# A change to a kernel

A Trainium2 kernel in raw Bass. Each change is traced through the code before it is run; then its result is given, and at the end why.

## The inputs

The reference program's inputs, by name, type and shape:

~~~text
x: float32 [2, 2048, 512]
ctx_1024: float32 [2, 128, 512]
mask_Bx1x1xS2_ik0: int32 [2, 1, 1, 128]
mask_1x1xSxS2_ik0: int32 [1, 1, 2048, 128]
g_xattn: float32 [1]
g_ffn: float32 [1]
L0_xattn_Wq: float32 [512, 512]
L0_xattn_bq: float32 [512]
L0_xattn_Wk: float32 [512, 512]
L0_xattn_bk: float32 [512]
L0_xattn_Wv: float32 [512, 512]
L0_xattn_bv: float32 [512]
L0_ffn_router: float32 [512, 8]
L0_ffn_experts_gate: float32 [8, 512, 256]
L0_ffn_experts_up: float32 [8, 512, 256]
L0_ffn_experts_down: float32 [8, 256, 512]
L0_ffn_shared_gate: float32 [512, 512]
L0_ffn_shared_up: float32 [512, 512]
L0_ffn_shared_down: float32 [512, 512]
~~~

## The kernel

This version passes the check below. Parts that the changes do not touch are left out, as marked.

~~~python
from contextlib import ExitStack
import concourse.bass as bass
import numpy as np
from concourse import mybir
F32, F16 = mybir.dt.float32, mybir.dt.float16
I32, U32 = mybir.dt.int32, mybir.dt.uint32
ALU = mybir.AluOpType
ACT = mybir.ActivationFunctionType
AX = mybir.AxisListType
P = 128
B, S, E = 2, 2048, 512
T = 128
H, D = 16, 32
NX, DX, DS, TOP = 8, 256, 512, 2
TOK = B * S
NT = TOK // P
EC = E // P
HG = H // EC
# ... lines 19 to 24 stand in the diff
X_SCALE = 1024.0
W_TOP = 16384.0
H_TOP = 16384.0
TINY = 2.0 ** -100
SMALL = 2.0 ** -40
LO_UP = 2048.0
EXPONENT = 0x7F800000
def build(nc, x, ctx_t, pad, sub, gates, wq_t, wk_t, wv_t, bq, bk, bv, router, w_gu, w_down, s_gu, s_down, out):
    x_tiles = x.rearrange("b (j p) d -> (b j) p d", p=P)
    out_tiles = out.rearrange("b (j p) d -> (b j) p d", p=P)
    sub_tiles = sub.rearrange("a b (j p) t -> (a b j) p t", p=P)
    HALF = NT // B
# ... lines 37 to 43 stand in the diff
            return ctx.enter_context(nc.sbuf_tensor(name, shape, dt))
        def sems(names):
            return [ctx.enter_context(nc.semaphore(n)) for n in names.split()]
        bank = [ctx.enter_context(nc.psum_tensor(f"bank{i}", [P, 512], F32)) for i in range(8)]
        SPREAD_COLS = 24
        CH = 2048
        XD = DX // P * E
        SD = DS // P * E
        EXPERT_CHUNKS, DOWN_CHUNKS = NX * EC * 2 * DX // CH, NX * XD // CH
        SHARED_AT = (EXPERT_CHUNKS + 1) * 2 * CH
        SDOWN_AT = SHARED_AT + 4 * CH
        weights = sb("weights", [P, (SDOWN_AT + 3 * SD) // 2])
        gu = weights[:, :].bitcast(F16)
        def slot(i):
            return weights[:, i * CH:(i + 1) * CH]
        def raw(i):
            return weights[:, bass.ds((i + 1) * CH, CH)]
        def halves(i):
            return [gu[:, bass.ds((2 * i + k) * CH, CH)] for k in range(2)]
        def shared_halves(i):
            return [gu[:, SHARED_AT + (2 * i + k) * CH:SHARED_AT + (2 * i + k + 1) * CH] for k in range(2)]
        swd = gu[:, SDOWN_AT:SDOWN_AT + 3 * SD].rearrange("p (a n) -> p a n", a=3)
        wq_raw, sd_raw = slot(EXPERT_CHUNKS), slot(2)
        ident = sb("ident", [P, P])
        ident16 = sb("ident16", [P, P], F16)
        before = sb("before", [P, P], F16)
        ones = sb("ones", [P, P], F16)
        pad_raw = sb("pad_raw", [P, B, T], I32)
        pad_bias = sb("pad_bias", [P, B, T])
        pad_keep = sb("pad_keep", [P, B, T])
        gate_raw = sb("gate_raw", [P, 2])
        gate = sb("gate", [P, 2])
        bq_s = sb("bq_s", [P, EC])
        bk_s = sb("bk_s", [P, EC])
        router_s = sb("router_s", [P, EC, NX])
        router_w = sb("router_w", [P, 2, EC, NX], F16)
        half_power = sb("half_power", [P, 1])
        peak = sb("peak", [P, P])
        peak_all = sb("peak_all", [P, SPREAD_COLS])
        peak_top = sb("peak_top", [P, 1])
        peak_diag = sb("peak_diag", [P, P])
        ones_f = sb("ones_f", [P, P])
        w_scale = sb("w_scale", [P, 6])
        w_back = sb("w_back", [P, 6])
        h_scale = sb("h_scale", [P, 1])
        half_back = sb("half_back", [P, 1])
        f_back = sb("f_back", [P, 1])
        expert_no = sb("expert_no", [P, NX])
        region_at = sb("region_at", [P, NX])
        token_no = sb("token_no", [P, HALF, B], I32)
        step_at = sb("step_at", [P, NT])
        upto_e = sb("upto_e", [P, NX, NX])
        slot_no = sb("slot_no", [P, SLOTS])
        zeros_i = sb("zeros_i", [P, LISTS // P], I32)
        seen = sb("seen", [P, NX], F16)
        prob_all = sb("prob_all", [P, NT * TOP])
        row_list = sb("row_list", [P, NT * TOP])
        row_all = sb("row_all", [P, NT * TOP], U32)
        slot_row = sb("slot_row", [P, SLOTS], I32)
        slot_expert = sb("slot_expert", [P, SLOTS], I32)
        ARENA = 23 * 1024
        arena = sb("arena", [P, ARENA])
        top = [0]
        def carve(cols):
            top[0] += cols
            assert top[0] <= ARENA, top[0]
            return arena[:, top[0] - cols:top[0]]
        wq = carve(EC * E).bitcast(F16).rearrange("p (a n) -> p a n", a=2)
        k_t = carve(B * EC * T).rearrange("p (c b t) -> p c b t", b=B, c=EC)
        vaug = carve(B * H * (D + 1)).rearrange("p (b h d) -> p b h d", b=B, h=H)
        score = [carve(H * T) for _ in range(2)]
        wk_s = score[0].rearrange("p (c n) -> p c n", c=EC)
        wv_s = score[1].rearrange("p (c n) -> p c n", c=EC)
        probs_t = [carve(HG * T) for _ in range(2)]
        x_in = [carve(E) for _ in range(2)]
        DOWN_END = (DOWN_CHUNKS + 1) * CH
        assert top[0] >= DOWN_END
        xn = [carve(E) for _ in range(2)]
        x_res = [carve(E) for _ in range(2)]
        x_halves = carve(E).bitcast(F16)
        x_hi, x_lo = x_halves[:, 0:E], x_halves[:, E:2 * E]
        q_t = [carve(E) for _ in range(2)]
        attn = carve(E)
        x1 = [carve(E) for _ in range(2)]
        xn2 = [carve(E) for _ in range(2)]
        MIXED_END = top[0]
        bv_s = attn
        ctx_s = arena[:, MIXED_END - 2 * E:MIXED_END].rearrange("p (c n) -> p c n", c=EC)
        x2t = [carve(E).bitcast(F16) for _ in range(2)]
        s_x1, s_t, s_base = carve(E), carve(DS), carve(E)
        s_h_hi, s_h_lo = carve(DS // 2).bitcast(F16), carve(DS // 2).bitcast(F16)
        sub_raw = carve(T).bitcast(I32)
        sub_bias = carve(T)
        mask_bias = [carve(T) for _ in range(2)]
        peaks_of = [carve(H) for _ in range(2)]
        peaks_neg = carve(HG)
        stats = [carve(6) for _ in range(2)]
        stats2 = [carve(6) for _ in range(2)]
        mv, mv2 = [carve(2) for _ in range(2)], [carve(2) for _ in range(2)]
        norm, norm2 = [carve(3) for _ in range(2)], [carve(3) for _ in range(2)]
        inv_sum = carve(H)
        logit_top, logit_neg = carve(1), carve(1)
        r_exp, r_sum, r_inv, r_prob, r_top = carve(NX), carve(1), carve(1), carve(NX), carve(NX)
        r_idx = carve(NX).bitcast(U32)
        r_idxf = carve(TOP)
        first = [carve(NX) for _ in range(2)]
        second = [carve(NX) for _ in range(2)]
        chosen = [carve(NX // 2).bitcast(F16) for _ in range(2)]
        at_row = carve(NX)
        junk = [carve(NX) for _ in range(2)]
        row_f = carve(TOP)
        LAST_LISTS = 8
        row_i = [carve(TOP).bitcast(U32) for _ in range(2 + LAST_LISTS)]
        tok_i = [carve(1).bitcast(I32) for _ in range(2 + LAST_LISTS)]
        reached = carve(NX * NT)
        n_tiles, upto, ahead = carve(NX), carve(NX), carve(NX)
        below = carve(NX * NX)
        passed = carve(SLOTS * NX)
        passed_n = carve(SLOTS * NX)
        expert_f, row_sf = carve(SLOTS), carve(SLOTS)
        later = carve(NT * TOP * (NX - 1))
        row_slots = carve(NT * TOP)
        top[0] = 0
        down = carve(DOWN_END).bitcast(F16)
        def by_expert(w):
            return w.rearrange("p (x n) -> p x n", n=XD)
        def down_raw(i):
            if i in (0, 3):
                return slot(EXPERT_CHUNKS)
            at = {1: DOWN_CHUNKS, 2: DOWN_CHUNKS - 1}[i] * CH
            return arena[:, at:at + CH]
        def down_halves(i):
            by_half = down[:, 2 * i * CH:2 * (i + 1) * CH].rearrange("p (x a n) -> p x a n", a=2, n=XD)
            return by_half[:, :, 0], by_half[:, :, 1]
        id_in = [carve(1).bitcast(I32) for _ in range(4)]
        xg = [carve(E) for _ in range(4)]
        g_hi = [carve(E // 2).bitcast(F16) for _ in range(2)]
        g_lo = [carve(E // 2).bitcast(F16) for _ in range(2)]
        g_act = [carve(DX) for _ in range(2)]
        g_h = [carve(DX) for _ in range(2)]
        g_h_hi = [carve(DX // 2).bitcast(F16) for _ in range(2)]
        g_h_lo = [carve(DX // 2).bitcast(F16) for _ in range(2)]
        g_top = carve(1)
        g_size = [carve(1) for _ in range(4)]
        g_scale = [carve(1) for _ in range(2)]
        g_ht = carve(DX).bitcast(F16)
        g_y = [carve(E) for _ in range(2)]
        assert top[0] <= MIXED_END
        top[0] = MIXED_END
        f_x = [carve(E).bitcast(F16) for _ in range(2)]
        f_x1 = [[carve(E) for _ in range(B)] for _ in range(2)]
        f_idx = [carve(B * TOP).bitcast(U32) for _ in range(2)]
        f_act = [carve(DS) for _ in range(2)]
        f_h = [carve(DS) for _ in range(2)]
        f_h_hi = [carve(DS // 2).bitcast(F16) for _ in range(2)]
        f_h_lo = [carve(DS // 2).bitcast(F16) for _ in range(2)]
        def row_at(i):
            return weights[:, i * E:(i + 1) * E]
        f_y = [[[row_at(4 * u + 2 * b + k) for k in range(TOP)] for b in range(B)] for u in range(2)]
        f_out = [[row_at(8 + 2 * u + b) for b in range(B)] for u in range(2)]
        small_in, kv_in, v_in, wq_in = sems("small_in kv_in v_in wq_in")
        shared_in, sdown_in, down_peak_in = sems("shared_in0 shared_in1"), *sems("sdown_in down_peak_in")
        expert_in, down_in = sems("expert_in0 expert_in1 expert_in2"), sems("down_in0 down_in1 down_in2 down_in3")
        x_here, res_here, xn2_out, x1_out, rows_out = (
            sems(f"{n}0 {n}1") for n in ("x_here", "res_here", "xn2_out", "x1_out", "rows_out"))
        x2t_out, s_x1_here, s_base_out, sp_passed = sems("x2t_out s_x1_here s_base_out sp_passed")
        sub_here, list_zero = sems("sub_here list_zero")
        id_here, xg_here = (sems(f"{n}0 {n}1 {n}2 {n}3") for n in ("id_here", "xg_here"))
        y_out = sems("y_out0 y_out1")
        f_x_here, f_x1_here, f_y_here, f_out_done = (sems(f"{n}0 {n}1") for n in ("f_x_here", "f_x1_here", "f_y_here", "f_out_done"))
        dve_passed, pool_passed, peak_step, peak_read = sems("dve_passed pool_passed peak_step peak_read")
        const_set, pool_set, peak_set, peak_moved, diag_ready, scale_set, prep_hi, prep_lo, kv_mm, kv_set, gate_set, router_hi, router_lo = sems(
            "const_set pool_set peak_set peak_moved diag_ready scale_set prep_hi prep_lo kv_mm kv_set gate_set router_hi router_lo")
        ln1_stats, ln1_mv, ln1_eps, ln1_std, ln1_norm, xn_ready = sems("ln1_stats ln1_mv ln1_eps ln1_std ln1_norm xn_ready")
        xt_done, hi_ready, lo_ready, q_done, q_ready = sems("xt_done hi_ready lo_ready q_done q_ready")
        sub_set, mask_half, mask_set = sems("sub_set mask_half mask_set")
        s_done, max_done, shift_done, exp_done, pt_done, pt_ready, av_done, neg_done = sems(
            "s_done max_done shift_done exp_done pt_done pt_ready av_done neg_done")
        inv_done, attn_done = sems("inv_done0 inv_done1"), sems("attn_done0 attn_done1")
        x1_ready, ln2_stats, ln2_mv, ln2_eps, ln2_std, xn2_ready = sems(
            "x1_ready ln2_stats ln2_mv ln2_eps ln2_std xn2_ready")
        x2t_done, x2t_hi_ready, x2t_ready, logits_done, logit_max, logit_shift, r_exp_done, r_inv_done, r_top_done = sems(
            "x2t_done x2t_hi_ready x2t_ready logits_done logit_max logit_shift r_exp_done r_inv_done r_top_done")
        r_idx_done, first_done, chosen_done, rank_done, at_row_done, row_f_done, row_ready, tok_ready, seen_done, seen_zero = sems(
            "r_idx_done first_done chosen_done rank_done at_row_done row_f_done row_ready tok_ready seen_done seen_zero")
# ... lines 229 to 237 left out
        def live(n, total):
            return not isinstance(n, int) or 0 <= n < total
        def need(eng, sem, value):
            if not isinstance(value, int) or value > 0:
                eng.wait_ge(sem, value)
        def hold(eng, passed_by, *waits):
            for sem, value in waits:
                need(eng, sem, value)
            if not all(isinstance(value, int) for _, value in waits):
# ... lines 247 to 261 left out
        def group(n, k, of=EC):
# ... lines 263 to 292 left out
        def list_at(n, u):
            return 2 + n - (NT - LAST_LISTS) if isinstance(n, int) and n >= NT - LAST_LISTS else u
# ... lines 295 to 307 left out
        def _(sp):
# ... lines 309 to 314 left out
            def body(J, v):
                n, j, u = tile(J, v, LX1 + 1)
                if live(n, NT):
                    sp.wait_ge(x1_ready, n + 1)
                    sp.dma_start(x1_dram[bass.ds(j * P + u * S, P), :], x1[u]).then_inc(x1_out[u], 16)
                n, j, u = tile(J, v, LX2 + 1)
                if live(n, NT):
                    sp.wait_ge(xn2_ready, n + 1)
                    sp.dma_start(xn_dram[bass.ds(j * P + u * S, P), :], xn2[u]).then_inc(xn2_out[u], 16)
                    if u == 0:
                        sp.wait_ge(x2t_ready, n + 1)
                        sp.dma_start(xt_dram[bass.ds(j, 1)].rearrange("a p d -> (a p) d"), x2t[u]).then_inc(x2t_out, 16)
                n, j, u = tile(J, v, 0)
                if live(n, NT):
                    need(sp, xn_ready, n - 1)
                    sp.dma_start(x_in[u], x_tiles[bass.ds(j + u * HALF, 1)].rearrange("a p d -> (a p) d")).then_inc(x_here[u], 16)
                    if u == 0:
                        need(sp, sub_set, j)
                        sp.dma_start(sub_raw, sub_tiles[bass.ds(j, 1)].rearrange("a p d -> (a p) d")).then_inc(sub_here, 16)
                n, j, u = tile(J, v, LX1 - 1)
                if live(n, NT):
                    need(sp, x1_ready, n - 1)
                    sp.dma_start(x_res[u], x_tiles[bass.ds(j + u * HALF, 1)].rearrange("a p d -> (a p) d")).then_inc(res_here[u], 16)
                n, j, u = tile(J, v, LB)
                if live(n, NT) and u == 1:
                    store_base(j)
                n, j, u = tile(J, v, LD - 1)
                if live(n, NT) and u == 1:
                    fetch_x1(j)
            def store_base(j):
                hold(sp, sp_passed, (s_base_done, j + 1))
                sp.dma_start(x1_dram[bass.ds(j * P + S, P), :], s_base).then_inc(s_base_out, 16)
            def fetch_x1(j):
                hold(sp, sp_passed, (x1_out[1], 16 * (j + 1)))
                hold(sp, sp_passed, (s_base_done, j))
                sp.dma_start(s_x1, x1_dram[bass.ds(j * P + S, P), :]).then_inc(s_x1_here, 16)
            def load_down(i):
                sp.dma_start(down_raw(i), down_src(i)).then_inc(down_in[i], 16)
            def beside(it):
                if it == 1:
                    sp.dma_start(wv_s, wv_t).then_inc(v_in, 16)
                if it == NT:
                    sp.wait_ge(prep_lo, EXPERT_LO + EXPERT_CHUNKS)
                    load_down(0)
            def store_x1(n):
                sp.wait_ge(x1_ready, n + 1)
                sp.dma_start(x1_dram[n // 2 * P + n % 2 * S:n // 2 * P + n % 2 * S + P, :], x1[n % 2]).then_inc(x1_out[n % 2], 16)
            def store_xn(n):
                sp.wait_ge(xn2_ready, n + 1)
                sp.dma_start(xn_dram[n // 2 * P + n % 2 * S:n // 2 * P + n % 2 * S + P, :], xn2[n % 2]).then_inc(xn2_out[n % 2], 16)
            pipeline(sp, body, NT, LAST, beside=beside, head=HEAD1)
            store_x1(N30)
            store_xn(N29)
            sp.wait_ge(av_done, EC * NT)
            load_down(1)
            load_down(2)
            sp.wait_ge(prep_lo, DOWN_LO + 1)
            load_down(3)
            store_xn(N30)
            store_x1(N31)
            sp.wait_ge(x2t_ready, N30 + 1)
            sp.dma_start(xt_dram[N30 // 2:N30 // 2 + 1].rearrange("a p d -> (a p) d"), x2t[0]).then_inc(x2t_out, 16)
            store_xn(N31)
            store_base(J27)
            fetch_x1(J29)
            sp.wait_ge(x2t_out, 16 * HALF)
            for u in range(2):
                sp.wait_ge(x1_out[u], 16 * HALF)
                sp.wait_ge(xn2_out[u], 16 * HALF)
                sp.wait_ge(rows_out[u], 16 * TOP * HALF)
            sp.wait_ge(plan_ready, 1)
            sp.drain().then_inc(pass1_over, 1)
            sp.wait_ge(pass1_over, 5)
            def body2(J, v):
                s, j, u = tile(J, v, 0, 4, SPAN2)
# ... lines 390 to 396 stand in the diff
                    sp.wait_ge(fu_done, FIRST + n - 1)
                    sp.dma_start(f_x[u], xt_dram[bass.ds(n, 1)].rearrange("a p d -> (a p) d")).then_inc(f_x_here[u], 16)
                n, j, u = tile(J, v, 1)
                if live(n, HALF):
                    need(sp, f_out_ready, B * (n - 1))
                    for b in range(B):
                        sp.dma_start(f_x1[u][b], x1_dram[bass.ds(n * P + b * S, P), :]).then_inc(f_x1_here[u], 16)
            def beside2(it):
                if it == 3:
                    store_base(J29)
                    fetch_x1(J31)
                if it == 7:
                    store_base(J31)
                if it == SLOTS:
                    sp.wait_ge(s_base_out, 16 * HALF)
                if it >= SLOTS:
                    body3((it - SLOTS) // 2, (it - SLOTS) % 2)
            pipeline(sp, body2, SLOTS, LAG2, SPAN2, beside=beside2)
            pipeline(sp, body3, HALF, LAG3, start=LAG2)
        @block.gpsimd
        def _(pool):
            g = nc.gpsimd
            g.memset(ident[:, :], 0.0).then_inc(pool_set, 1)
            g.memset(ones[:, :], 1.0).then_inc(pool_set, 1)
            g.memset(half_power[:, :], -0.5).then_inc(pool_set, 1)
            g.memset(zeros_i[:, :], 0).then_inc(pool_set, 1)
            g.memset(seen[:, :], 0.0).then_inc(seen_zero, 1)
# ... lines 424 to 430 stand in the diff
                            pattern=[[1, P]], channel_multiplier=-1).then_inc(const_set, 1)
            g.iota(expert_no[:, :], [[1, NX]], base=0, channel_multiplier=0, allow_small_or_imprecise_dtypes=True).then_inc(const_set, 1)
            g.iota(region_at[:, :], [[REGION, NX]], base=0, channel_multiplier=0, allow_small_or_imprecise_dtypes=True).then_inc(const_set, 1)
            g.iota(token_no[:, :, :], [[P, HALF], [S, B]], base=0, channel_multiplier=1).then_inc(const_set, 1)
            g.iota(step_at[:, :], [[P, NT]], base=0, channel_multiplier=0, allow_small_or_imprecise_dtypes=True).then_inc(const_set, 1)
            g.iota(slot_no[:, :], [[1, SLOTS]], base=0, channel_multiplier=0, allow_small_or_imprecise_dtypes=True).then_inc(const_set, 1)
            g.iota(upto_e[:, :, :], [[1, NX], [-1, NX]], base=0, channel_multiplier=0, allow_small_or_imprecise_dtypes=True).then_inc(const_set, 1)
            pool.wait_ge(small_in, 96)
            pool.wait_ge(const_set, 8)
            g.tensor_scalar(upto_e[:, :, :], upto_e[:, :, :], 0.0, None, ALU.is_ge).then_inc(const_set, 1)
            g.tensor_scalar(pad_bias[:, :, :], pad_raw[:, :, :], 0.0, MASKED, ALU.is_equal, ALU.mult).then_inc(const_set, 1)
# ... lines 442 to 456 stand in the diff
                g.tensor_scalar(norm2[u][:, 0:1], mv2[u][:, 1:2], EPS, None, ALU.add).then_inc(ln2_eps, 1)
                pool.wait_ge(ln2_eps, n + 1)
                g.tensor_tensor(norm2[u][:, 1:2], norm2[u][:, 0:1], half_power[:, :], ALU.pow).then_inc(ln2_std, 1)
            def body(J, v):
                def shift(k):
                    n, j, u = tile(J, v, LS)
                    if live(n, NT):
                        pool.wait_ge(max_done, group(n, k))
                        sc = score[u].rearrange("p (h t) -> p h t", h=H)[:, k * HG:(k + 1) * HG, :]
                        mx = peaks_of[u][:, k * HG:(k + 1) * HG].unsqueeze(2).to_broadcast([P, HG, T])
                        g.tensor_tensor(sc, sc, mx, ALU.subtract).then_inc(shift_done, 1)
                shift(0)
                n, j, u = tile(J, v, LS - 1)
                if live(n, NT):
                    if u == 0:
                        hold(pool, pool_passed, (sub_here, 16 * (j + 1)))
                        g.tensor_scalar(sub_bias, sub_raw, 0.0, MASKED, ALU.is_equal, ALU.mult).then_inc(sub_set, 1)
                    pool.wait_ge(sub_set, j + 1)
                    need(pool, max_done, group(n - 2, EC - 1))
                    g.tensor_tensor(mask_bias[u], sub_bias, pad_keep[:, u, :], ALU.mult).then_inc(mask_half, 1)
                shift(1)
                if live(n, NT):
                    pool.wait_ge(mask_half, n + 1)
                    g.tensor_tensor(mask_bias[u], mask_bias[u], pad_bias[:, u, :], ALU.add).then_inc(mask_set, 1)
                shift(2)
                n, j, u = tile(J, v, LX1)
                if live(n, NT):
                    second_norm(n, u)
                n, j, u = tile(J, v, 0)
                if live(n, NT):
                    hold(pool, pool_passed, (ln1_mv, n + 1))
                    g.tensor_scalar(norm[u][:, 0:1], mv[u][:, 1:2], EPS, None, ALU.add).then_inc(ln1_eps, 1)
                    pool.wait_ge(ln1_eps, n + 1)
                    g.tensor_tensor(norm[u][:, 1:2], norm[u][:, 0:1], half_power[:, :], ALU.pow).then_inc(ln1_std, 1)
                    hold(pool, pool_passed, (ln1_std, n + 1))
                    g.tensor_scalar(norm[u][:, 2:3], mv[u][:, 0:1], norm[u][:, 1:2], -1.0, ALU.mult, ALU.mult).then_inc(ln1_norm, 1)
                n, j, u = tile(J, v, LK)
                if live(n, NT):
                    rows_of(n, j, u)
            pipeline(pool, body, NT, LAST, head=HEAD1)
            second_norm(N31, 1)
            for n in (N28, N29, N30, N31):
                rows_of(n, n // 2, n % 2)
            g.drain().then_inc(pass1_over, 1)
            pool.wait_ge(pass1_over, 5)
            def body2(J, v):
                s, j, u = tile(J, v, 0, 4, SPAN2)
                if live(s, SLOTS):
                    hold(pool, pool_passed, (gt_done, s - 3), (id_here[u], 16 * (j + 1)))
                    g.indirect_dma_start(xg[u], None, xn_dram, bass.IndirectOffsetOnAxis(ap=id_in[u], axis=0)).then_inc(xg_here[u], 16)
            def body3(J, v):
                n, j, u = tile(J, v, 1)
                if live(n, HALF):
                    need(pool, f_y_here[u], 16 * B * TOP * j)
                    g.tensor_copy(f_idx[u], row_all[:, bass.ds(n * (B * TOP), B * TOP)]).then_inc(f_idx_ready, 1)
                    hold(pool, pool_passed, (f_idx_ready, n + 1), (f_out_ready, B * (n - 1)))
                    for b in range(B):
                        for k in range(TOP):
                            at = b * TOP + k
                            g.indirect_dma_start(f_y[u][b][k], None, y_dram,
                                                 bass.IndirectOffsetOnAxis(ap=f_idx[u][:, at:at + 1], axis=0)).then_inc(f_y_here[u], 16)
            def beside2(it):
                if it == SLOTS + 1:
                    for u in range(2):
                        pool.wait_ge(y_out[u], 16 * ((SLOTS + 1 - u) // 2))
                if it >= SLOTS:
                    body3((it - SLOTS) // 2, (it - SLOTS) % 2)
            pipeline(pool, body2, SLOTS, LAG2, SPAN2, beside=beside2)
            pipeline(pool, body3, HALF, LAG3, start=LAG2)
        @block.scalar
        def _(act):
# ... lines 528 to 536 left out
            def body(J, v):
# ... lines 538 to 552 left out
                    need(act, fd_done, j)
                    a.activation(s_h_hi, s_t, ACT.Copy, scale=1.0 / LO_UP).then_inc(f_h_hi_done, 1)
                take_probs(0)
                if isinstance(J, int) and SPAN1 * J + v == NT + LV - 1:
                    act.wait_ge(q_done, NT)
                    down_high(0)
                n, j, u = tile(J, v, 1)
                if live(n, NT):
                    act.wait_ge(ln1_norm, n + 1)
                    need(act, xt_done, n - 1)
                    a.activation(xn[u], x_in[u], ACT.Identity, scale=norm[u][:, 1:2], bias=norm[u][:, 2:3]).then_inc(xn_ready, 1)
                take_probs(1)
                n, j, u = tile(J, v, LQ)
                if live(n, NT):
                    act.wait_ge(xt_done, n + 1)
                    need(act, q_done, n)
                    a.activation(x_hi, bank[0][:, :], ACT.Copy, scale=X_SCALE).then_inc(hi_ready, 1)
                exponent(0)
                n, j, u = tile(J, v, LR)
                if live(n, NT):
                    act.wait_ge(logit_shift, n + 1)
                    need(act, r_idx_done, n)
                    a.activation(r_exp, bank[1][:, 0:NX], ACT.Exp, scale=w_back[:, 4:5], bias=logit_neg, accum_out=r_sum).then_inc(r_exp_done, 1)
                if isinstance(J, int):
                    midway(SPAN1 * J + v)
                elif v == 0:
                    split_high(J)
                exponent(1)
                take_probs(2)
                n, j, u = tile(J, v, LX2)
                if live(n, NT):
                    act.wait_ge(x2t_done, n + 1)
                    need(act, logits_done, n - 1)
                    if u == 0:
                        need(act, x2t_out, 16 * j)
                    else:
                        need(act, fu_done, j)
                    a.activation(x2t[u][:, 0:E], bank[1][:, :], ACT.Copy, scale=X_SCALE).then_inc(x2t_hi_ready, 1)
                take_probs(3)
                n, j, u = tile(J, v, LG)
                if live(n, NT) and u == 1:
                    act.wait_ge(fu_done, j + 1)
                    need(act, f_h_lo_done, j)
                    a.activation(s_t, bank[G_BANK][:, :], ACT.Tanh, scale=half_back[:, :]).then_inc(f_act_ready, 1)
                exponent(2)
                n, j, u = tile(J, v, LS)
                if live(n, NT):
                    act.wait_ge(neg_done, n + 1)
                    for h in range(H - HG, H):
                        sc = score[u][:, h * T:(h + 1) * T]
                        last = a.activation(sc, sc, ACT.Exp, bias=peaks_neg[:, h - H + HG:h - H + HG + 1])
                    last.then_inc(exp_done, 1)
                n, j, u = tile(J, v, LQ)
                if live(n, NT):
                    act.wait_ge(q_done, n + 1)
                    need(act, s_done, group(n - 2, EC - 1))
                    for c in range(EC):
                        last = a.activation(q_t[u][:, c * P:(c + 1) * P], bank[0][:, c * P:(c + 1) * P], ACT.Identity,
                                            scale=w_back[:, 0:1], bias=bq_s[:, c:c + 1])
                    last.then_inc(q_ready, 1)
            def load_expert(i):
                act.dma_start(raw(i), expert_src(i)).then_inc(expert_in[expert_group(i)], 16)
            def beside(it):
                if it == 0:
                    for i in range(2):
                        act.dma_start(slot(i), shared_src(i)).then_inc(shared_in[i], 16)
                    act.dma_start(sd_raw, s_down_flat).then_inc(sdown_in, 16)
# ... lines 620 to 625 stand in the diff
                        load_expert(i)
                if it == SHARED_IT + 2:
                    act.wait_ge(scale_set, 3)
                    a.activation(shared_halves(0)[0], slot(0), ACT.Copy, scale=w_scale[:, 5:6]).then_inc(prep_hi, 1)
                if it == 7:
                    act.wait_ge(peak_step, 3 + DOWN_CHUNKS)
                    for i in range(2, 6):
                        load_expert(i)
                if it == 9:
                    act.wait_ge(prep_lo, SDOWN_LO + 1)
                    for i in range(2):
                        load_expert(i)
                if it == SPREAD_IT:
                    act.wait_ge(scale_set, 6)
            def midway(it):
                if it == SHARED_IT + 3:
                    a.activation(shared_halves(1)[0], slot(1), ACT.Copy, scale=w_scale[:, 5:6]).then_inc(prep_hi, 1)
                if it == SHARED_IT + 4:
                    act.wait_ge(scale_set, 4)
                    a.activation(swd[:, 0, :], sd_raw, ACT.Copy, scale=w_scale[:, 3:4]).then_inc(prep_hi, 1)
                if it == SHARED_IT + 5:
                    act.wait_ge(prep_hi, SDOWN_HI + 1)
                    a.activation(swd[:, 2, :], swd[:, 0, :], ACT.Copy, scale=1.0 / LO_UP).then_inc(prep_hi, 1)
            def down_high(i):
                act.wait_ge(prep_lo, DOWN_LO + (3 if i == 3 else 0))
                act.wait_ge(down_in[i], 16)
                a.activation(down_halves(i)[0], by_expert(down_raw(i)), ACT.Copy, scale=w_scale[:, 2:3]).then_inc(prep_hi, 1)
            def split_high(J):
                i = J - SPLIT_J
                act.wait_ge(prep_lo, EXPERT_LO + i)
                a.activation(halves(i)[0], raw(i), ACT.Copy, scale=w_scale[:, 1:2]).then_inc(prep_hi, 1)
            def router_exp(n):
                act.wait_ge(logit_shift, n + 1)
                act.wait_ge(r_idx_done, n)
                a.activation(r_exp, bank[LOGIT_BANK[n]][:, 0:NX], ACT.Exp, scale=w_back[:, 4:5], bias=logit_neg, accum_out=r_sum).then_inc(r_exp_done, 1)
            def shared_tanh(j):
                act.wait_ge(fu_done, j + 1)
                act.wait_ge(f_h_lo_done, j)
                a.activation(s_t, bank[GATE_BANK[j]][:, :], ACT.Tanh, scale=half_back[:, :]).then_inc(f_act_ready, 1)
            def shared_high(j):
                act.wait_ge(f_h_ready, j + 1)
                act.wait_ge(fd_done, j)
                a.activation(s_h_hi, s_t, ACT.Copy, scale=1.0 / LO_UP).then_inc(f_h_hi_done, 1)
            pipeline(act, body, NT, LAST, beside=beside, head=HEAD1)
            router_exp(N29)
            shared_high(J27)
            act.wait_ge(x2t_done, N30 + 1)
            act.wait_ge(logits_done, N29)
            act.wait_ge(x2t_out, 16 * (HALF - 1))
            a.activation(x2t[0][:, 0:E], bank[TURN_BANK[N30]][:, :], ACT.Copy, scale=X_SCALE).then_inc(x2t_hi_ready, 1)
            act.wait_ge(x2t_done, N31 + 1)
            act.wait_ge(q_done, NT)
            a.activation(x_hi, bank[TURN_BANK[N31]][:, :], ACT.Copy, scale=X_SCALE).then_inc(x2t_hi_ready, 1)
            router_exp(N30)
            router_exp(N31)
            a.drain().then_inc(pass1_over, 1)
            act.wait_ge(av_done, EC * NT)
            down_high(1)
            shared_tanh(J29)
            down_high(2)
            shared_high(J29)
            shared_tanh(J31)
            act.wait_ge(pass1_over, 5)
            def body2(J, v):
                s, j, u = tile(J, v, 3, 2, SPAN2)
                if live(s, SLOTS):
                    act.wait_ge(g_ht_done, s + 1)
# ... lines 693 to 695 left out
                if live(s, SLOTS):
                    act.wait_ge(g_y_ready, s + 1)
                    act.dma_start(y_dram[bass.ds(s * P, P), :], g_y[u]).then_inc(y_out[u], 16)
# ... lines 699 to 713 left out
            def body3(J, v):
# ... lines 715 to 720 left out
                if live(n, HALF):
                    for b in (1, 0):
                        act.wait_ge(f_out_ready, B * n + 2 - b)
                        act.dma_start(out_tiles[bass.ds(n + b * HALF, 1)].rearrange("a p d -> (a p) d"), f_out[u][b]).then_inc(f_out_done[u], 16)
# ... lines 725 to 741 left out
        def _(dve):
            d = nc.vector
            dve.wait_ge(pool_set, 6)
# ... lines 745 to 760 left out
            def scale_of(i, col, least=TINY):
# ... lines 762 to 764 left out
                bits = w_back[:, i:i + 1].bitcast(I32)
# ... lines 766 to 800 left out
            def body(J, v):
# ... lines 802 to 811 left out
                def normalise(half, lag):
                    n, j, u = tile(J, v, lag)
                    if live(n, NT):
# ... lines 815 to 819 left out
                        d.tensor_tensor(attn[:, half * hs * D:(half + 1) * hs * D].rearrange("p (h d) -> p h d", h=hs), av[:, :, 0:D],
                                        inv.unsqueeze(2).to_broadcast([P, hs, D]), ALU.mult).then_inc(attn_done[half], 1)
# ... lines 822 to 860 left out
                if isinstance(J, int) and SPAN1 * J + v == NT + LV - 1:
                    down_low(0)
                normalise(0, LV)
                if isinstance(J, int):
# ... lines 865 to 891 left out
                if live(n7, NT):
# ... lines 893 to 896 left out
                    d.tensor_scalar(prob_all[:, bass.ds(n7 * TOP, TOP)], r_top[:, 0:TOP], r_inv, gate[:, 1:2], ALU.mult, ALU.mult)
                    dve.wait_ge(first_done, n7 + 1)
                    d.tensor_tensor(chosen[u7], first[u7], second[u7], ALU.add).then_inc(chosen_done, 1)
                if live(n8, NT):
                    at = list_at(n8, u8)
                    dve.wait_ge(row_f_done, n8 + 1)
                    if at == u8:
                        need(dve, rows_out[u8], 16 * TOP * j8)
                    d.tensor_copy(row_i[at], row_f).then_inc(row_ready, 1)
                    d.tensor_copy(row_list[:, bass.ds(n8 * TOP, TOP)], row_f)
# ... lines 907 to 910 left out
                if isinstance(J, int) and SPAN1 * J + v == EXPERT_IT + 1:
                    top_peaks(3)
                if isinstance(J, int) and SPAN1 * J + v == EXPERT_IT + 2:
# ... lines 914 to 928 left out
            def shared_base(j, at=G_BANK):
# ... lines 930 to 932 left out
                d.scalar_tensor_tensor(s_base, bank[at][:, :], f_back[:, :], s_x1, ALU.mult, ALU.add).then_inc(s_base_done, 1)
# ... lines 934 to 1005 left out
            def plan():
# ... lines 1007 to 1009 left out
                link(d.tensor_tensor(r3, bank[0][:, 0:NX].unsqueeze(2).to_broadcast([P, NX, NT]),
                                     step_at[:, :].unsqueeze(1).to_broadcast([P, NX, NT]), ALU.is_gt))
                link(d.tensor_reduce(n_tiles, r3, AX.X, ALU.add))
                d.tensor_scalar(ahead, n_tiles, -float(P), float(REGION), ALU.mult, ALU.add)
                link(d.tensor_tensor(le, upto_e[:, :, :], n_tiles.unsqueeze(1).to_broadcast([P, NX, NX]), ALU.mult))
# ... lines 1015 to 1017 left out
                link(d.tensor_tensor(p3, slot_no[:, :].unsqueeze(2).to_broadcast([P, SLOTS, NX]),
                                     upto.unsqueeze(1).to_broadcast([P, SLOTS, NX]), ALU.is_ge))
                link(d.tensor_tensor(pn, p3, ahead.unsqueeze(1).to_broadcast([P, SLOTS, NX]), ALU.mult))
# ... lines 1021 to 1026 left out
            def rows_to_slots():
                l3 = later.rearrange("p (r e) -> p r e", e=NX - 1)
                link(d.tensor_tensor(l3, row_list[:, :].unsqueeze(2).to_broadcast([P, NT * TOP, NX - 1]),
                                     region_at[:, 1:NX].unsqueeze(1).to_broadcast([P, NT * TOP, NX - 1]), ALU.is_ge))
                link(d.tensor_tensor(l3, l3, ahead[:, 0:NX - 1].unsqueeze(1).to_broadcast([P, NT * TOP, NX - 1]), ALU.mult))
# ... lines 1032 to 1046 left out
            def rows_listed(n):
# ... lines 1048 to 1052 left out
                d.tensor_copy(row_i[list_at(n, u)], row_f).then_inc(row_ready, 1)
# ... lines 1054 to 1082 left out
            def last_rows():
# ... lines 1084 to 1089 left out
                d.tensor_tensor(attn[:, hs * D:2 * hs * D].rearrange("p (h d) -> p h d", h=hs), av[:, :, 0:D],
                                inv.unsqueeze(2).to_broadcast([P, hs, D]), ALU.mult).then_inc(attn_done[1], 1)
# ... lines 1092 to 1163 left out
            def body3(J, v):
# ... lines 1165 to 1169 left out
                if live(n, HALF):
                    def prob(b, k):
                        return prob_all[:, bass.ds(n * (B * TOP) + (b * TOP + k), 1)]
# ... lines 1173 to 1206 left out
        def _(pe):
# ... lines 1208 to 1228 left out
            pe.wait_ge(pool_set, 6)
# ... lines 1230 to 1244 left out
            def it_is_first(n, k):
                return isinstance(n, int) and n == 0 and k == 0
            def shared(c, part, half, dc):
                at = (2 * c + part) * DS + dc * P
                return gu[:, bass.ds(SHARED_AT + (2 * (at // CH) + half) * CH + at % CH, P)]
            def shared_product(dst, x, part, dcs):
                for dc in dcs:
                    for c in range(EC):
                        x_hi_c, x_lo_c = x[:, c * P:(c + 1) * P], x[:, E + c * P:E + (c + 1) * P]
                        at = dst[:, dc * P:(dc + 1) * P]
                        t.matmul(at, shared(c, part, 0, dc), x_hi_c, start=(c == 0), stop=False)
                        t.matmul(at, shared(c, part, 0, dc), x_lo_c, start=False, stop=False)
                        last = t.matmul(at, shared(c, part, 1, dc), x_hi_c, start=False, stop=(c == EC - 1))
# ... lines 1258 to 1266 left out
            def body(J, v):
# ... lines 1268 to 1287 left out
                def mix_values(k):
                    n, j, u = tile(J, v, LV)
                    if live(n, NT):
# ... lines 1291 to 1297 left out
                        for h in range(HG):
                            at = (k % 2 * HG + h) * (D + 1)
                            last = t.matmul(bank[A_BANK][:, at:at + D + 1], probs_t[k % 2][:, h * P:(h + 1) * P],
                                            vaug[:, u, k * HG + h, :], start=True, stop=True)
                        last.then_inc(av_done, 1)
                def queries(chunks):
                    n, j, u = tile(J, v, LQ)
                    if live(n, NT):
# ... lines 1306 to 1308 left out
                        for co in chunks:
                            dst = bank[0][:, co * P:(co + 1) * P]
                            for ci in range(EC):
                                at = ci * E + co * P
                                xs = slice(ci * P, (ci + 1) * P)
                                t.matmul(dst, wq[:, 0, at:at + P], x_hi[:, xs], start=(ci == 0), stop=False)
                                t.matmul(dst, wq[:, 0, at:at + P], x_lo[:, xs], start=False, stop=False)
                                last = t.matmul(dst, wq[:, 1, at:at + P], x_hi[:, xs], start=False, stop=(ci == EC - 1))
                        if chunks[-1] == EC - 1:
                            last.then_inc(q_done, 1)
                def shared_up(half):
                    n, j, u = tile(J, v, LU + half)
                    if live(n, NT) and u == 1:
                        if half == 0:
                            pe.wait_ge(x2t_ready, n + 1)
                            need(pe, f_h_ready, j)
                            if isinstance(j, int) and j == 0:
                                pe.wait_ge(prep_lo, SHARED_LO + 2)
                        shared_product(bank[U_BANK], x2t[u], 1, (2 * half, 2 * half + 1))
                def shared_rest(half):
# ... lines 1329 to 1336 left out
                    if live(n, NT) and u == 1:
                        if half == 0:
                            pe.wait_ge(f_h_lo_done, j + 1)
                            if isinstance(j, int) and j == 0:
# ... lines 1341 to 1372 left out
                if isinstance(J, int) and SPAN1 * J + v == EXPERT_IT + 1:
                    turn_peaks(3)
                if isinstance(J, int) and SPAN1 * J + v == EXPERT_IT + 2:
# ... lines 1376 to 1450 left out
            def body2(J, v):
# ... lines 1452 to 1464 left out
                if live(s, SLOTS):
                    e = pe.value_load(slot_expert[0:1, bass.ds(s, 1)], min_val=0, max_val=NX - 1)
# ... lines 1467 to 1469 left out
                    split_product(bank[2 + u][:, :], g_hi[u], g_lo[u],
                                  lambda c: gu[:, bass.ds(e * (2 * CH) + c * w, w)],
                                  lambda c: gu[:, bass.ds(e * (2 * CH) + (CH + c * w), w)]).then_inc(gu_done, 1)
                s, j, u = tile(J, v, 3, 2, SPAN2)
                if live(s, SLOTS):
                    e = pe.value_load(slot_expert[0:1, bass.ds(s, 1)], min_val=0, max_val=NX - 1)
                    pe.wait_ge(g_ht_ready, s + 1)
                    need(pe, g_y_ready, s - 1)
                    if isinstance(s, int) and s == 0:
                        pe.wait_ge(prep_lo, ALL_LO)
                    split_product(bank[6 + u][:, :], g_ht[:, 0:DX], g_ht[:, DX:2 * DX],
                                  lambda c: down[:, bass.ds(e * (2 * XD) + c * E, E)],
                                  lambda c: down[:, bass.ds(e * (2 * XD) + (XD + c * E), E)], DX // P).then_inc(gd_done, 1)
# ... lines 1483 to 1512 left out
def kernel(**inputs):
# ... lines 1514 to 1523 left out
    gate_up = np.concatenate([got["L0_ffn_experts_gate"], got["L0_ffn_experts_up"]], axis=-1)
    shared_gate_up = np.concatenate([got["L0_ffn_shared_gate"], got["L0_ffn_shared_up"]], axis=-1)
# ... lines 1526 to 1545 left out
    args = [nc.dram_tensor(k, v.shape, mybir.dt.from_np(v.dtype), kind="ExternalInput").ap() for k, v in arrays.items()]
    out = nc.dram_tensor("out", (B, S, E), F32, kind="ExternalOutput").ap()
# ... lines 1548 to 1550 left out
~~~

## The check

Each version is built for the chip and then run in the instruction-level simulator with its race detector on. The run must end, and the outputs must be finite and agree with the reference within bounds. A version can fail by a data race, a semaphore race, a deadlock, NaN or inf, wrong values, a read of memory that it has not written, or a refusal by the build. The simulator fills memory that was never written with NaN and refuses most reads of bytes that still belong to an earlier tile.

## Change 1, to the kernel above

~~~diff
--- before.py
+++ after.py
@@ -19,6 +19,7 @@
 REGION = TOK
 SLOTS = TOK * TOP // P + NX - 1
 LISTS = (NX + 1) * REGION
+LINE = 16
 EPS = 1e-5
 MASKED = -1e30
 LOWEST = -3e38
@@ -37,7 +38,7 @@
     x1_dram = nc.dram_tensor("x1_rows", [TOK, E], F32).ap()
     xn_dram = nc.dram_tensor("normed_rows", [TOK, E], F32).ap()
     xt_dram = nc.dram_tensor("normed_transposed", [HALF, P, 2 * E], F16).ap()
-    list_dram = nc.dram_tensor("token_of_row", [LISTS, 1], I32).ap()
+    list_dram = nc.dram_tensor("token_of_row", [LISTS, LINE], I32).ap()
     y_dram = nc.dram_tensor("expert_rows", [SLOTS * P, E], F32).ap()
     with ExitStack() as ctx:
         def sb(name, shape, dt=F32):
@@ -390,7 +391,7 @@
                 if live(s, SLOTS):
                     need(sp, xg_here[u], 16 * j)
                     r = sp.value_load(slot_row[0:1, bass.ds(s, 1)], min_val=0, max_val=LISTS - P)
-                    sp.dma_start(id_in[u], list_dram[bass.ds(r, P), :]).then_inc(id_here[u], 16)
+                    sp.dma_start(id_in[u], list_dram[bass.ds(r, P), 0:1], allow_slow_non_contiguous=True).then_inc(id_here[u], 16)
             def body3(J, v):
                 n, j, u = tile(J, v, 0)
                 if live(n, HALF):
@@ -424,7 +425,6 @@
             g.memset(ones_f[:, :], 1.0).then_inc(pool_set, 1)
             g.memset(peak[:, :], 0.0).then_inc(pool_set, 1)
             pool.wait_ge(pool_set, 6)
-            pool.dma_start(list_dram.rearrange("(p n) a -> p (n a)", p=P), zeros_i[:, :]).then_inc(list_zero, 16)
             g.affine_select(out=ident[:, :], in_=ident[:, :], compare_op=ALU.not_equal, fill=1.0, base=0,
                             pattern=[[-1, P]], channel_multiplier=1).then_inc(const_set, 1)
             g.affine_select(out=before[:, :], in_=ones[:, :], compare_op=ALU.is_gt, fill=0.0, base=0,
@@ -442,15 +442,16 @@
             pool.wait_ge(const_set, 10)
             g.tensor_scalar(pad_keep[:, :, :], pad_bias[:, :, :], 0.0, None, ALU.is_equal).then_inc(const_set, 1)
             pool.wait_ge(const_set, 11)
-            pool.wait_ge(list_zero, 16)
             def rows_of(n, j, u):
                 at = list_at(n, u)
+                if isinstance(n, int) and n == 0:
+                    pool.wait_ge(list_zero, 16)
                 if at == u:
                     need(pool, rows_out[u], 16 * TOP * j)
                 g.tensor_copy(tok_i[at], token_no[:, :, :].rearrange("p j b -> p (j b)")[:, bass.ds(n, 1)]).then_inc(tok_ready, 1)
                 hold(pool, pool_passed, (tok_ready, n + 1), (row_ready, n + 1))
                 for k in range(TOP):
-                    g.indirect_dma_start(list_dram, bass.IndirectOffsetOnAxis(ap=row_i[at][:, k:k + 1], axis=0),
+                    g.indirect_dma_start(list_dram[:, 0:1], bass.IndirectOffsetOnAxis(ap=row_i[at][:, k:k + 1], axis=0),
                                          tok_i[at], None).then_inc(rows_out[u], 16)
             def second_norm(n, u):
                 hold(pool, pool_passed, (ln2_mv, n + 1))
@@ -620,6 +621,10 @@
                 if it == 1:
                     for i in range(DOWN_CHUNKS):
                         act.dma_start(slot(3 + i), down_src(i)).then_inc(down_peak_in, 16)
+                if it == 4:
+                    lines = list_dram.rearrange("(p n) a -> p (n a)", p=P).rearrange("p (a n) -> p a n", a=LINE)
+                    act.wait_ge(pool_set, 6)
+                    act.dma_start(lines, zeros_i[:, :].unsqueeze(1).to_broadcast([P, LINE, LISTS // P])).then_inc(list_zero, 16)
                 if it == 3:
                     act.wait_ge(prep_lo, 1)
                     for i in (6, 7):
~~~

### Trace

**1. Hunks in order.**
- Constants: `LINE = 16` is added.
- `list_dram` goes from `[LISTS, 1]` to `[LISTS, LINE]` I32 in DRAM.
- SP `body2`: the id load reads `list_dram[bass.ds(r, P), 0:1]` into `id_in[u]`, with `allow_slow_non_contiguous=True`, and increments `id_here[u]`.
- Pool preamble: the zeroing DMA from `zeros_i` (`list_zero`, 16) is removed.
- Pool: the preamble `list_zero` wait moves into `rows_of`, under a test for integer `n == 0`. The scatter target becomes `list_dram[:, 0:1]`.
- ACT `beside`: at `it == 4`, a wait on `pool_set` 6, then a DMA from a broadcast of `zeros_i` to all of `list_dram`, incrementing `list_zero` by 16.

**2. Shapes of the new zeroing DMA.** TOK = 4096, REGION = 4096, LISTS = 9 * 4096 = 36864, and LISTS // P = 288. The first rearrange gives `[128, 288 * 16]` = `[128, 4608]`, and the second splits it with `a=16`, giving `[128, 16, 288]`. The source `zeros_i[:, :].unsqueeze(1).to_broadcast([P, LINE, LISTS // P])` is `[128, 16, 288]` as well. Does each destination word occur once? Partition p owns words 4608p to 4608p + 4607, and a steps 288, so there is no overlap. The total is 128 * 4608 * 4 = 2,359,296 bytes, exactly the enlarged tensor. A zero-step source dimension is a repeated source, which the Trainium skill allows; its prohibition on repeats concerns destinations. The source stays on its own partitions because partitions come from dim 0.

**3. Legality on the ACT queue.** Both sides are I32, so there is no cast and no accumulate, and hardware descriptor generation can carry it. Descriptor count: 128 partitions over 16 engines is 8 rows each, 8 * 16 = 128 runs of 1152 bytes per engine. That is far below 65,535.

**4. Is `zeros_i` written before the new read?** The printed increments of `pool_set` are ident, ones, half_power, zeros_i, ones_f and peak: six. `seen` increments `seen_zero` instead. `act.wait_ge(pool_set, 6)` therefore needs the zeros memset to be complete. The printed code does not write `zeros_i` again, and `sb("zeros_i", ...)` lies outside the arena that is carved anew.

**5. Does every scatter follow the zeroing?** The first scatters are in `rows_of(0, 0, 0)`. There `list_at(0, 0)` returns 0, `pool.wait_ge(list_zero, 16)` runs, then come the token copy, the `hold`, and two indirect DMAs. Only one DMA increments `list_zero`, so 16 can only mean that all its data landed. For n = 1, a middle n = 14, and N31, no wait is repeated, but Pool issues in order behind the n = 0 wait. These scatters are issued after a completed wait, so no claim about DMA completion order is needed.

**6. Can n = 0 arrive as a register, so that the test is false?** `live` treats every register n as live, so the rolled loop must start at or after lag LK; otherwise it would run a negative tile. Only a loop starting exactly on LK would carry n = 0 in a register. The values of HEAD1 and LK and the body of `pipeline` are left out. PE uses the same idiom in `isinstance(n, int) and n == 0 and k == 0`, but for another lag, so that does not settle LK. This remains a small unsettled possibility of a data race.

**7. Does the moved wait form a cycle?** Pool reaches it at iteration LK, at the end of `body`. The row numbers come after attention, normalisation, router logits, and `row_ready`, hence at a late lag. ACT issues the DMA at `it == 4`. Its wait needs only Pool's preamble memsets, and Pool's preamble no longer waits on a list transfer. The work Pool owes ACT up to iteration 4 (`ln1_norm` and the early shifts) is issued before Pool's LK iteration. Thus ACT can reach the DMA while Pool still advances. The source order, with `it == 4` printed before `it == 3`, is harmless because each call has one value of `it`.

**8. Neighbours of the removed Pool DMA.** `pool.wait_ge(pool_set, 6)` stays before the affine selects. The removed preamble wait on `list_zero` ordered only the list's contents. The `const_set` waits at 8, 10 and 11 remain for the other operands.

**9. The id read.** `r` is at most LISTS − P = 36736, so rows up to 36863 are in range. The slice is `[128, 1]` with a step of 16 words, starting at word 16r, and `id_in[u]` is `[128, 1]`. Each descriptor moves 4 bytes; this is slow but legal, and the flag declares it. Every column-0 word was zeroed, so padded rows give token 0, as before. For order, SP waits for both `rows_out[u]` at 16 * TOP * HALF and `pass1_over` 5; every scatter is behind Pool's `list_zero` wait, and Pool's drain follows all of them. Slot s = 0 loads after this, as do s = 15 and s = 70 (SLOTS = 64 + 7 = 71).

**10. The scatter address.** `row_i` holds row numbers, the offset is on axis 0, and the view `list_dram[:, 0:1]` starts at offset 0 with a row step of 16. Row r should land at word 16r, the same word the id load reads. If the builder derived the index coefficient from the view's width (1) instead of its row step (16), row r would land at word r and most ids would read 0, giving wrong values. The printed code has no other scatter or gather on a column slice of DRAM, and the Trainium skill does not say how that coefficient is formed. The access pattern itself names the correct row step, so no printed line produces the fault.

**11. Duplicate indices.** The Trainium skill warns that rows repeated within one scatter lose all but one writer. The row numbers are unchanged, each row now has its own 64 bytes, and only its first word is written. The two scatters for k = 0 and 1 write distinct list rows, as ranked per expert.

**12. Weighing.** No printed line gives a certain fault. The riskiest new access is the ACT zeroing against the first scatter, closed by `pool.wait_ge(list_zero, 16)` at n = 0. The residual risks are the coefficient of the sliced scatter, which would show as wrong values, and HEAD1 against LK, which would show as a race. The forecast is a pass.

Verdict before the run: it passes the check (chance of passing: 73 in 100).

### Result

The version was refused by the build.

~~~text
AssertionError: indirect_dma_start: the indexed AP [[16, 36864], [1, 1]] (in_ when in_offset is given, out when out_offset is given) must be contiguous. The chip reads each indexed row at base + index * (product of the sizes after the offset axis) and ignores the AP's strides. Index a contiguous view instead, for example flatten the tensor and multiply the indices by the real row stride.
  line 256, in pipeline: written_out(range(start, head * span))
  line 253, in written_out: body(it // span, it % span)
  line 496, in body: rows_of(n, j, u)
  line 454, in rows_of: g.indirect_dma_start(list_dram[:, 0:1], bass.IndirectOffsetOnAxis(ap=row_i[at][:, k:k + 1], axis=0),
~~~

## Trying a fix

Step 10 foresaw this fault: `list_dram[:, 0:1]` is the refused `[[16, 36864], [1, 1]]`, with stride 16 but a trailing-size product of 1. The repair needs a flat contiguous view and indices multiplied by `LINE` at both printed writes of `row_i`.

~~~diff
--- before.py
+++ after.py
@@ -452,5 +452,5 @@
                 hold(pool, pool_passed, (tok_ready, n + 1), (row_ready, n + 1))
                 for k in range(TOP):
-                    g.indirect_dma_start(list_dram[:, 0:1], bass.IndirectOffsetOnAxis(ap=row_i[at][:, k:k + 1], axis=0),
+                    g.indirect_dma_start(list_dram.rearrange("r (l a) -> (r l) a", a=1), bass.IndirectOffsetOnAxis(ap=row_i[at][:, k:k + 1], axis=0),
                                          tok_i[at], None).then_inc(rows_out[u], 16)
             def second_norm(n, u):
@@ -908,5 +908,5 @@
                     if at == u8:
                         need(dve, rows_out[u8], 16 * TOP * j8)
-                    d.tensor_copy(row_i[at], row_f).then_inc(row_ready, 1)
+                    d.tensor_scalar(row_i[at], row_f, float(LINE), None, ALU.mult).then_inc(row_ready, 1)
                     d.tensor_copy(row_list[:, bass.ds(n8 * TOP, TOP)], row_f)
                 n, j, u = tile(J, v, LX2)
@@ -1056,5 +1056,5 @@
                 d.tensor_tensor_reduce(junk[1], at_row, second[u], 1.0, 0.0, ALU.mult, ALU.add, row_f[:, 1:2]).then_inc(row_f_done, 1)
                 dve.wait_ge(row_f_done, n + 1)
-                d.tensor_copy(row_i[list_at(n, u)], row_f).then_inc(row_ready, 1)
+                d.tensor_scalar(row_i[list_at(n, u)], row_f, float(LINE), None, ALU.mult).then_inc(row_ready, 1)
                 d.tensor_copy(row_list[:, n * TOP:(n + 1) * TOP], row_f)
             def logit_peak(n):
~~~

The flat view has 589,824 rows of one word, so index 16r reaches the word that the id load reads. Products stay below 2^24, hence exact in fp32, while `row_list` keeps unscaled rows. Semaphore counts and space are unchanged. The risks are a left-out reader or writer of `row_i`, a limit on the longer axis, and a fault in the new zeroing DMA that the refusal hid. A pass is likely. Chance of passing: 85 in 100.

The patched version passed the check.

The run confirms that the flat view builds and that both `row_i` writes with the factor `LINE` give right values without a reported race; it was not run on a chip. The patch cures the fault for the check and gives up no part of the change: the scatter still writes one word per 64-byte row. The try's "Step 10 foresaw this fault" goes too far: step 10 raised the address coefficient, expected wrong values at most, and set the doubt aside; it foresaw no refusal. No run tested either `row_i` write alone, and any use of `row_i` in left-out lines went unread.

## Why change 1 failed

The rule comes from the message: an indexed row is found from its index and the sizes after the offset axis alone, and the strides of the view play no part. Before the change `list_dram` was `[LISTS, 1]` and indexed whole, so its row step equalled that product and unscaled row numbers reached the right words.

On a chip. The build refuses this version, so no program exists and nothing reaches a chip.

The trace in hindsight. Step 10 found the right operand, and even the right arithmetic ("row r would land at word r"), but closed on "The access pattern itself names the correct row step, so no printed line produces the fault." That assumed indirect addressing follows the view's stride. It also named only wrong values and did not ask whether the builder accepts a strided indexed operand; legality was weighed only for the zeroing DMA (step 3) and the id read (step 9).

The printed code gave a warning: the other printed indirect transfers index `xn_dram` and `y_dram` whole, and the old scatter did the same with `list_dram`. Step 10 noticed this difference, but step 12 kept the coefficient only as a residual risk of wrong values, and its "No printed line gives a certain fault" is false: the scatter line is refused. Step 11's "each row now has its own 64 bytes, and only its first word is written" rests on the same assumption: by the message's rule, 16 neighbouring row numbers would share one 64-byte line. It holds for the patched version, whose indices are scaled.

On step 6's doubt, the traceback shows the first `rows_of` called from `written_out` in the head, over a Python `range`, so its n is an integer and n = 0 can meet the `list_zero` wait. The patched version keeps that wait and passed the race detector. The counts in steps 2, 3 and 9 hold.

To carry over. When a change gives `indirect_dma_start` a new view as its indexed operand, check that the view is contiguous; in particular, compare its row step with the product of the sizes after the offset axis. If they differ, the build refuses it. One repair is to index a flat contiguous view and to see that every index that reaches it has been multiplied by the real row step.
